# First raw-engine version of a pre-norm decoder layer: distance-gated causal attention, cross-attention and a routed-by-position expert FFN, with hand-placed semaphores

A Trainium2 kernel in raw Bass, reviewed for correctness before it was run.

## The reference

~~~python
import numpy as np
import jax
import jax.numpy as jnp
def _softmax(x, axis=-1):
    return jax.nn.softmax(x, axis=axis)
def _gelu(x):
    return jax.nn.gelu(x, approximate=True)
def _silu(x):
    return jax.nn.silu(x)
def _sigmoid(x):
    return jax.nn.sigmoid(x)
def _layernorm(x, axis=-1, eps=1e-05):
    m = jnp.mean(x, axis=axis, keepdims=True)
    v = jnp.var(x, axis=axis, keepdims=True)
    return (x - m) / jnp.sqrt(v + eps)
def _scatter_add(tgt, idx, src, axis=0):
    return tgt.at[idx].add(src)
def _segment_sum(src, seg, n):
    return jax.ops.segment_sum(src, seg, n)
kernel_name = 'mk_decoder_preln_d1_seqx_r8_1fac6d'
def setup_inputs(seed: int=0):
    np.random.seed(seed)
    _w = jnp.asarray
    def _rec_inputs():
        import jax
        import jax.numpy as jnp
        _rk = jax.random.key(seed)
        x = 0.0002417 + 0.9998 * jax.random.normal(jax.random.fold_in(_rk, 1), (4, 512, 128), jnp.float32)
        _lenS = 512 - jax.random.randint(jax.random.fold_in(_rk, 7), (4,), 0, max(1, 512 // 4) + 1, jnp.int32)
        _lenS2 = 77 - jax.random.randint(jax.random.fold_in(_rk, 8), (4,), 0, max(1, 77 // 4) + 1, jnp.int32)
        _ctx_1024P = jax.random.normal(jax.random.fold_in(_rk, 11), (4, 16, 128), jnp.float32)
        _ctx_1024c = jax.random.dirichlet(jax.random.fold_in(_rk, 511), 0.3 * jnp.ones((16,), jnp.float32), (4, 77))
        _ctx_1024t = jnp.einsum('bsk,bkd->bsd', _ctx_1024c, _ctx_1024P)
        _ctx_1024t = _ctx_1024t * jax.lax.rsqrt(jnp.mean(jnp.square(_ctx_1024t)) + 1e-12) * 0.953939
        ctx_1024 = 7.22013e-05 + 1.00017 * (_ctx_1024t + 0.3 * jax.random.normal(jax.random.fold_in(_rk, 611), (4, 77, 128), jnp.float32))
        return (x, ctx_1024)
    x, ctx_1024 = _rec_inputs()
    def _L0_attn_setup():
        import jax, jax.numpy as jnp
        import numpy as np
        B, N, D_IN, D_OUT, H = (2, 256, 128, 128, 16)
        HEAD_DIM = D_OUT // H
        key = jax.random.key(seed)
        ks = jax.random.split(key, 8)
        s = 0.02
        return {'x': jax.random.normal(ks[0], (B, N, D_IN), dtype=jnp.float32), 'Wq': jax.random.normal(ks[1], (D_IN, D_OUT), dtype=jnp.float32) * s, 'Wk': jax.random.normal(ks[2], (D_IN, D_OUT), dtype=jnp.float32) * s, 'Wv': jax.random.normal(ks[3], (D_IN, D_OUT), dtype=jnp.float32) * s, 'Wo': jax.random.normal(ks[4], (D_OUT, D_OUT), dtype=jnp.float32) * s, 'bo': jnp.zeros((D_OUT,), dtype=jnp.float32), 'w': jax.random.uniform(ks[5], (H,), dtype=jnp.float32), 'v': jax.random.uniform(ks[6], (H,), dtype=jnp.float32)}
    _L0_attn_all = _L0_attn_setup()
    _L0_attn_in = {k: v for k, v in _L0_attn_all.items() if k in ('Wq', 'Wk', 'Wv', 'Wo', 'bo', 'w', 'v')}
    del _L0_attn_all
    def _L0_xattn_setup():
        import jax, jax.numpy as jnp
        import numpy as np
        D_MODEL = 128
        B, S = (4, 256)
        key = jax.random.key(seed)
        ks = jax.random.split(key, 10)
        s = 1.0 / np.sqrt(D_MODEL)
        return {'k': jax.random.normal(ks[0], (B, S, D_MODEL), jnp.float32), 'v': jax.random.normal(ks[1], (B, S, D_MODEL), jnp.float32), 'q': jax.random.normal(ks[2], (B, S, D_MODEL), jnp.float32), 'Wk': jax.random.normal(ks[3], (D_MODEL, D_MODEL), jnp.float32) * s, 'Wv': jax.random.normal(ks[4], (D_MODEL, D_MODEL), jnp.float32) * s, 'bv': jnp.zeros((D_MODEL,), jnp.float32), 'Wq': jax.random.normal(ks[5], (D_MODEL, D_MODEL), jnp.float32) * s, 'bq': jnp.zeros((D_MODEL,), jnp.float32), 'Wo': jax.random.normal(ks[6], (D_MODEL, D_MODEL), jnp.float32) * s, 'bo': jnp.zeros((D_MODEL,), jnp.float32)}
    _L0_xattn_all = _L0_xattn_setup()
    _L0_xattn_in = {k: v for k, v in _L0_xattn_all.items() if k in ('Wk', 'Wv', 'bv', 'Wq', 'bq', 'Wo', 'bo')}
    del _L0_xattn_all
    def _L0_ffn_setup():
        import jax, jax.numpy as jnp
        import numpy as np
        MICRO_BATCHES = 2
        TOP_K = 2
        NUM_EXPERTS = 8
        B, S, D = (4, 512, 128)
        H = 4 * D
        key = jax.random.key(seed)
        ks = jax.random.split(key, 8)
        s = 0.02
        return {'x': jax.random.normal(ks[0], (B, S, D), jnp.float32), 'ln_scale': jnp.ones((D,), jnp.float32), 'ln_bias': jnp.zeros((D,), jnp.float32), 'attn_w': jax.random.normal(ks[1], (D, D), jnp.float32) * s, 'attn_b': jnp.zeros((D,), jnp.float32), 'gate_w': jax.random.normal(ks[2], (NUM_EXPERTS, D), jnp.float32) * s, 'w1': jax.random.normal(ks[3], (NUM_EXPERTS, D, H), jnp.float32) * s, 'b1': jnp.zeros((NUM_EXPERTS, H), jnp.float32), 'w2': jax.random.normal(ks[4], (NUM_EXPERTS, H, D), jnp.float32) * s, 'b2': jnp.zeros((NUM_EXPERTS, D), jnp.float32), 'next_w': jax.random.normal(ks[5], (D, D), jnp.float32) * s, 'next_b': jnp.zeros((D,), jnp.float32)}
    _L0_ffn_all = _L0_ffn_setup()
    _L0_ffn_in = {k: v for k, v in _L0_ffn_all.items() if k in ('ln_scale', 'ln_bias', 'attn_w', 'attn_b', 'gate_w', 'w1', 'b1', 'w2', 'b2', 'next_w', 'next_b')}
    del _L0_ffn_all
    return {'x': x, 'ctx_1024': ctx_1024, 'L0_attn_Wq': _L0_attn_in['Wq'], 'L0_attn_Wk': _L0_attn_in['Wk'], 'L0_attn_Wv': _L0_attn_in['Wv'], 'L0_attn_Wo': _L0_attn_in['Wo'], 'L0_attn_bo': _L0_attn_in['bo'], 'L0_attn_w': _L0_attn_in['w'], 'L0_attn_v': _L0_attn_in['v'], 'L0_xattn_Wk': _L0_xattn_in['Wk'], 'L0_xattn_Wv': _L0_xattn_in['Wv'], 'L0_xattn_bv': _L0_xattn_in['bv'], 'L0_xattn_Wq': _L0_xattn_in['Wq'], 'L0_xattn_bq': _L0_xattn_in['bq'], 'L0_xattn_Wo': _L0_xattn_in['Wo'], 'L0_xattn_bo': _L0_xattn_in['bo'], 'L0_ffn_ln_scale': _L0_ffn_in['ln_scale'], 'L0_ffn_ln_bias': _L0_ffn_in['ln_bias'], 'L0_ffn_attn_w': _L0_ffn_in['attn_w'], 'L0_ffn_attn_b': _L0_ffn_in['attn_b'], 'L0_ffn_gate_w': _L0_ffn_in['gate_w'], 'L0_ffn_w1': _L0_ffn_in['w1'], 'L0_ffn_b1': _L0_ffn_in['b1'], 'L0_ffn_w2': _L0_ffn_in['w2'], 'L0_ffn_b2': _L0_ffn_in['b2'], 'L0_ffn_next_w': _L0_ffn_in['next_w'], 'L0_ffn_next_b': _L0_ffn_in['next_b']}
def reference(x, ctx_1024, L0_attn_Wq, L0_attn_Wk, L0_attn_Wv, L0_attn_Wo, L0_attn_bo, L0_attn_w, L0_attn_v, L0_xattn_Wk, L0_xattn_Wv, L0_xattn_bv, L0_xattn_Wq, L0_xattn_bq, L0_xattn_Wo, L0_xattn_bo, L0_ffn_ln_scale, L0_ffn_ln_bias, L0_ffn_attn_w, L0_ffn_attn_b, L0_ffn_gate_w, L0_ffn_w1, L0_ffn_b1, L0_ffn_w2, L0_ffn_b2, L0_ffn_next_w, L0_ffn_next_b):
    import jax
    import jax.numpy as jnp
    def _L0_attn_ref(x, Wq, Wk, Wv, Wo, bo, w, v):
        import jax, jax.numpy as jnp
        import numpy as np
        B, N, D_IN, D_OUT, H = (2, 256, 128, 128, 16)
        HEAD_DIM = D_OUT // H
        b, n, _ = x.shape
        h = w.shape[0]
        hd = Wq.shape[1] // h
        def proj(W):
            return (x @ W).reshape(b, n, h, hd).transpose(0, 2, 1, 3)
        q, k, val = (proj(Wq), proj(Wk), proj(Wv))
        pos = jnp.arange(n)
        R = jnp.abs(pos[:, None] - pos[None, :]).astype(x.dtype)
        wv = w[:, None, None]
        vv = v[:, None, None]
        R_hat = (1.0 + jnp.exp(vv)) / (1.0 + jnp.exp(vv - wv * R))
        scores = jax.nn.relu(jnp.einsum('bhqd,bhkd->bhqk', q, k)) * R_hat[None]
        causal = jnp.triu(jnp.ones((n, n), dtype=bool), k=1)
        scores = jnp.where(causal[None, None], -jnp.inf, scores)
        attn = jax.nn.softmax(scores / np.sqrt(hd).astype(x.dtype), axis=-1)
        ctx = jnp.einsum('bhqk,bhkd->bhqd', attn, val)
        ctx = ctx.transpose(0, 2, 1, 3).reshape(b, n, h * hd)
        return ctx @ Wo + bo
    def _L0_xattn_ref(k, v, q, Wk, Wv, bv, Wq, bq, Wo, bo):
        import jax, jax.numpy as jnp
        import numpy as np
        D_MODEL = 128
        B, S = (4, 256)
        kp = jnp.einsum('bsd,ed->bse', k, Wk)
        vp = jnp.einsum('bsd,ed->bse', v, Wv) + bv
        qp = jnp.einsum('bsd,ed->bse', q, Wq) + bq
        scale = 1.0 / jnp.sqrt(jnp.float32(kp.shape[-1]))
        scores = jnp.einsum('bqd,bkd->bqk', qp, kp) * scale
        probs = jax.nn.softmax(scores, axis=-1)
        ctx = jnp.einsum('bqk,bkd->bqd', probs, vp)
        return jnp.einsum('bqd,ed->bqe', ctx, Wo) + bo
    def _L0_ffn_ref(x, ln_scale, ln_bias, attn_w, attn_b, gate_w, w1, b1, w2, b2, next_w, next_b):
        import jax, jax.numpy as jnp
        import numpy as np
        MICRO_BATCHES = 2
        TOP_K = 2
        NUM_EXPERTS = 8
        B, S, D = (4, 512, 128)
        H = 4 * D
        b, s, d = x.shape
        flat = x.reshape(b * s, d)
        mu = jnp.mean(flat, axis=-1, keepdims=True)
        var = jnp.mean((flat - mu) ** 2, axis=-1, keepdims=True)
        xn = (flat - mu) * jax.lax.rsqrt(var + 1e-05) * ln_scale + ln_bias
        x_attn = xn @ attn_w.T + attn_b + flat
        logits = x_attn @ gate_w.T
        _vals, _idx = jax.lax.top_k(logits, TOP_K)
        e = w1.shape[0]
        n = b * s // (MICRO_BATCHES * e)
        xe = x_attn.reshape(MICRO_BATCHES, e, n, d)
        h = jax.nn.gelu(jnp.einsum('mend,edh->menh', xe, w1) + b1[None, :, None, :], approximate=False)
        eo = jnp.einsum('menh,ehd->mend', h, w2) + b2[None, :, None, :]
        eo = eo.reshape(b * s, d)
        out = jax.nn.gelu(eo @ next_w.T + next_b, approximate=False)
        return out.reshape(b, s, d)
    x = x + _L0_attn_ref(_layernorm(x, axis=-1), L0_attn_Wq, L0_attn_Wk, L0_attn_Wv, L0_attn_Wo, L0_attn_bo, L0_attn_w, L0_attn_v)
    x = x + _L0_xattn_ref(ctx_1024, ctx_1024, _layernorm(x, axis=-1), L0_xattn_Wk, L0_xattn_Wv, L0_xattn_bv, L0_xattn_Wq, L0_xattn_bq, L0_xattn_Wo, L0_xattn_bo)
    x = x + _L0_ffn_ref(_layernorm(x, axis=-1), L0_ffn_ln_scale, L0_ffn_ln_bias, L0_ffn_attn_w, L0_ffn_attn_b, L0_ffn_gate_w, L0_ffn_w1, L0_ffn_b1, L0_ffn_w2, L0_ffn_b2, L0_ffn_next_w, L0_ffn_next_b)
    return x
_drawn_inputs = setup_inputs
def setup_inputs(seed=0):
    import zlib
    import numpy as np
    out = dict(_drawn_inputs(seed))
    spreads = {'L0_attn_bo': (0.0, 0.334),
     'L0_xattn_bv': (0.0, 0.284),
     'L0_xattn_bq': (0.0, 1.034),
     'L0_xattn_bo': (0.0, 0.393),
     'L0_ffn_ln_scale': (1.0, 0.6),
     'L0_ffn_ln_bias': (0.0, 0.8),
     'L0_ffn_attn_b': (0.0, 0.8),
     'L0_ffn_b1': (0.0, 0.8),
     'L0_ffn_b2': (0.0, 0.8),
     'L0_ffn_next_b': (0.0, 0.8)}
    factors = {'L0_attn_Wq': 8.0,
     'L0_attn_Wk': 8.0,
     'L0_attn_Wv': 8.0,
     'L0_attn_Wo': 8.0,
     'L0_attn_w': 8.0,
     'L0_attn_v': 8.0,
     'L0_ffn_attn_w': 8.0,
     'L0_ffn_w1': 8.0,
     'L0_ffn_w2': 8.0,
     'L0_ffn_next_w': 5.122}
    for name, (base, spread) in spreads.items():
        noise = np.random.default_rng([zlib.crc32(name.encode()), seed]).standard_normal(out[name].shape)
        drawn = base * np.exp(spread * noise) if base else spread * noise
        out[name] = jnp.asarray(drawn.astype(out[name].dtype))
    for name, factor in factors.items():
        out[name] = (out[name] * factor).astype(out[name].dtype)
    return out
~~~

## The kernel

A first version; none has passed the check yet.

The kernel runs the whole decoder layer in one launch, with five hand-written engine streams tied together by semaphores. Self-attention splits Q and K into three bf16 parts stacked along the contraction axis, so that one matmul gives near-fp32 scores. The distance gate is read through a reversed view of a skewed strip, and scores, transposes, exponentials and value products are pipelined over eight PSUM banks. The dense tail covers the output projections, cross-attention, three layer norms and the expert FFN, and reuses the gate and split buffers for FFN data.

~~~python
from contextlib import ExitStack
import concourse.bass as bass
from concourse import mybir
ALU = mybir.AluOpType
ACT = mybir.ActivationFunctionType
AX = mybir.AxisListType
F32 = mybir.dt.float32
BF16 = mybir.dt.bfloat16
P = 128
LN_EPS = 1e-5
Q_PART = (0, 0, 1, 0, 2, 1)
K_PART = (0, 1, 0, 2, 0, 1)
SLOTS = len(Q_PART)
ROW_B1, ROW_B2, ROW_XBQ, ROW_LN_SCALE, ROW_LN_BIAS, ROW_ATTN_B, VEC_ROWS = 0, 32, 40, 41, 42, 43, 44
def decoder_kernel(nc, x, ctx_1024, L0_attn_Wq, L0_attn_Wk, L0_attn_Wv, L0_attn_Wo, L0_attn_bo, L0_attn_w,
                   L0_attn_v, L0_xattn_Wk, L0_xattn_Wv, L0_xattn_bv, L0_xattn_Wq, L0_xattn_bq, L0_xattn_Wo,
                   L0_xattn_bo, L0_ffn_ln_scale, L0_ffn_ln_bias, L0_ffn_attn_w, L0_ffn_attn_b, L0_ffn_w1,
                   L0_ffn_b1, L0_ffn_w2, L0_ffn_b2, L0_ffn_next_w, L0_ffn_next_b, out):
    B, N, D = x.shape
    H = L0_attn_w.shape[0]
    HD = D // H
    CL = ctx_1024.shape[1]
    E, _, FF = L0_ffn_w1.shape
    QT = N // P
    T = B * QT
    FC = FF // P
    HG = 4
    G = H // HG
    UNITS = G * QT
    STEPS = UNITS * HG
    VW = HD + 1
    MB = T // E
    STRIP = N + P
    SCORE_SCALE = 1.0 / float(HD) ** 0.5
    X_SCALE = 1.0 / float(D) ** 0.5
    assert D == P and T % E == 0 and HG * 32 == P
    with ExitStack() as ctx:
        def sb(name, shape, dt=F32):
            return ctx.enter_context(nc.sbuf_tensor(name, shape, dt))
        def sem(name):
            return ctx.enter_context(nc.semaphore(name))
        strip_dram = nc.dram_tensor("strip_scratch", [H, STRIP], F32, kind="Internal").ap()
        stack_dram = nc.dram_tensor("stack_scratch", [B, 2, H, SLOTS, HD, N], BF16, kind="Internal").ap()
        bank = ctx.enter_context(nc.psum_tensor("bank", [P, 8, 512], F32))
        ident = sb("ident", [P, P])
        res = sb("res", [P, T, D])
        norm = sb("norm", [P, T, D])
        flat = sb("flat", [P, T, D])
        featA = sb("featA", [P, B, N])
        featB = sb("featB", [P, B, N])
        xat = sb("xat", [P, B, N])
        stats = sb("stats", [P, QT, 6])
        mv = sb("mv", [P, T, 2])
        rstd = sb("rstd", [P, T])
        mhalf = sb("mhalf", [P, QT])
        parts = sb("parts", [P, B, 2, 3, N], BF16)
        q_stack = sb("q_stack", [P, H // 2, N], BF16)
        k_stack = sb("k_stack", [P, H // 2, N], BF16)
        gate = sb("gate", [P, H, N])
        zbuf = sb("zbuf", [P, 4, N])
        probT = sb("probT", [P, 2 * HG, N])
        v_all = sb("v_all", [P, B, QT, H, VW])
        v_cur = sb("v_cur", [P, QT, H, VW])
        rowmax = sb("rowmax", [P, 4])
        o_sb = sb("o_sb", [P, 2, P])
        ctx_sum = sb("ctx_sum", [P, T, H, VW])
        ctx_rec = sb("ctx_rec", [P, T, H])
        wq = sb("wq", [P, D])
        wk = sb("wk", [P, D])
        wv = sb("wv", [P, D])
        wo = sb("wo", [P, D])
        raw_w = sb("raw_w", [P, 6, D])
        wT = sb("wT", [P, 6, D])
        XWK, XWV, XWQ, XWO, FAW, FNW = range(6)
        vecs = sb("vecs", [VEC_ROWS, P])
        vecT = sb("vecT", [P, VEC_ROWS])
        bo_b = sb("bo_b", [P, D])
        bv_b = sb("bv_b", [P, D])
        xbo_b = sb("xbo_b", [P, D])
        nb_b = sb("nb_b", [P, D])
        ctx_in = sb("ctx_in", [CL, B, D])
        ctxT = sb("ctxT", [P, B, CL])
        kpT = sb("kpT", [P, B, CL])
        vp = sb("vp", [CL, B, D])
        xmax = sb("xmax", [P, T])
        xsum = sb("xsum", [P, T])
        xrec = sb("xrec", [P, T])
        w1 = sb("w1", [P, E, FF])
        hw = sb("hw", [H, 8])
        dist = sb("dist", [H, N])
        strip = sb("strip", [H, STRIP])
        w2 = parts[:, :, :, :, :].rearrange("p b k r n -> p (b k r n)").bitcast(F32)[:, 0:E * FC * D].rearrange(
            "p (e c d) -> p e c d", e=E, c=FC)
        hid = gate[:, 0:4, :].rearrange("p a (c n) -> p (a c) n", c=2)
        eo = gate[:, 4:5, :].rearrange("p a (c n) -> p (a c) n", c=2)
        pre = gate[:, 5:6, :].rearrange("p a (c n) -> p (a c) n", c=2)
        act_out = gate[:, 6:7, :].rearrange("p a (c n) -> p (a c) n", c=2)
        y_out = gate[:, 7:8, :].rearrange("p a (c n) -> p (a c) n", c=2)
        ld_x = [sem(f"ld_x{b}") for b in range(B)]
        ld_hw, ld_proj, ld_vec, ld_raw, ld_bc, ld_ctx, ld_wo, ld_ffn = (
            sem(n) for n in ("ld_hw", "ld_proj", "ld_vec", "ld_raw", "ld_bc", "ld_ctx", "ld_wo", "ld_ffn"))
        pool_step, dve_step, act_step = sem("pool_step"), sem("dve_step"), sem("act_step")
        ident_ready, dist_ready, e_ready, strip_ready = (
            sem(n) for n in ("ident_ready", "dist_ready", "e_ready", "strip_ready"))
        negw_ready = sem("negw_ready")
        strip_written, gate_loaded = sem("strip_written"), sem("gate_loaded")
        ln_stats, ln_rstd, ln_done = sem("ln_stats"), sem("ln_rstd"), sem("ln_done")
        xnT_psum, xnT_ready = sem("xnT_psum"), sem("xnT_ready")
        qk_psum, qk_hi, qk_res, qk_mid, qk_lo = (
            sem(n) for n in ("qk_psum", "qk_hi", "qk_res", "qk_mid", "qk_lo"))
        v_psum, v_ready = sem("v_psum"), sem("v_ready")
        side_psum, side_ready = sem("side_psum"), sem("side_ready")
        biased = sem("biased")
        stack_written = sem("stack_written")
        stack_loaded = [sem(f"stack_loaded{g}") for g in range(G)]
        v_copied, o_zero = sem("v_copied"), sem("o_zero")
        score_ready, gated, shifted, turned, exped, masked, pv_done, o_copied, o_turned, ctx_saved = (
            sem(n) for n in ("score_ready", "gated", "shifted", "turned", "exped", "masked", "pv_done",
                             "o_copied", "o_turned", "ctx_saved"))
        d_psum = [sem(f"d_psum{i}") for i in range(10)]
        d_out = [sem(f"d_out{i}") for i in range(10)]
        xmax_ready = sem("xmax_ready")
        up_psum, hid_ready, down_psum, eo_ready, next_psum, pre_ready, act_ready, y_ready = (
            sem(n) for n in ("up_psum", "hid_ready", "down_psum", "eo_ready", "next_psum", "pre_ready",
                             "act_ready", "y_ready"))
        y_stored = [sem("y_stored0"), sem("y_stored1")]
        x_v = x.rearrange("b (q p) d -> b p q d", p=P)
        out_v = out.rearrange("b (q p) d -> p (b q) d", p=P)
        def steps():
            for s in range(STEPS):
                u = s // HG
                yield s, u, u // QT, u % QT, (u // QT) * HG + s % HG
        def ln(k, b):
            return k * B + b + 1
        block = ctx.enter_context(nc.Block())
        @block.sync
        def _(sp):
            sp.dma_start(res[:, 0:QT, :], x_v[0]).then_inc(ld_x[0], 16)
            sp.dma_start(hw[:, 0:1], L0_attn_w.rearrange("(h o) -> h o", o=1)).then_inc(ld_hw, 16)
            sp.dma_start(hw[:, 1:2], L0_attn_v.rearrange("(h o) -> h o", o=1)).then_inc(ld_hw, 16)
            for dst, src in ((wq, L0_attn_Wq), (wk, L0_attn_Wk), (wv, L0_attn_Wv)):
                sp.dma_start(dst[:, :], src).then_inc(ld_proj, 16)
            for b in range(1, B):
                sp.dma_start(res[:, b * QT:(b + 1) * QT, :], x_v[b]).then_inc(ld_x[b], 16)
            sp.dma_start(vecs[ROW_B1:ROW_B1 + E * FC, :],
                         L0_ffn_b1.rearrange("e (c p) -> (e c) p", p=P)).then_inc(ld_vec, 16)
            sp.dma_start(vecs[ROW_B2:ROW_B2 + E, :], L0_ffn_b2).then_inc(ld_vec, 16)
            for row, src in ((ROW_XBQ, L0_xattn_bq), (ROW_LN_SCALE, L0_ffn_ln_scale),
                             (ROW_LN_BIAS, L0_ffn_ln_bias), (ROW_ATTN_B, L0_ffn_attn_b)):
                sp.dma_start(vecs[row:row + 1, :], src.rearrange("(o d) -> o d", o=1)).then_inc(ld_vec, 16)
            for i, src in enumerate((L0_xattn_Wk, L0_xattn_Wv, L0_xattn_Wq, L0_xattn_Wo, L0_ffn_attn_w,
                                     L0_ffn_next_w)):
                sp.dma_start(raw_w[:, i, :], src).then_inc(ld_raw, 16)
            sp.dma_start(ctx_in[:, :, :], ctx_1024.rearrange("b s d -> s b d")).then_inc(ld_ctx, 16)
            for dst, src in ((bo_b, L0_attn_bo), (bv_b, L0_xattn_bv), (xbo_b, L0_xattn_bo),
                             (nb_b, L0_ffn_next_b)):
                sp.dma_start(dst[:, :], bass.AP(tensor=src.tensor, offset=0, ap=[[0, P], [1, D]])
                             ).then_inc(ld_bc, 16)
            sp.dma_start(wo[:, :], L0_attn_Wo).then_inc(ld_wo, 16)
            sp.wait_ge(strip_ready, 1)
            sp.dma_start(strip_dram, strip[:, :]).then_inc(strip_written, 16)
            sp.wait_ge(strip_written, 16)
            for g in range(G):
                sp.dma_start(gate[:, g * HG:(g + 1) * HG, :],
                             bass.AP(tensor=strip_dram.tensor, offset=g * HG * STRIP,
                                     ap=[[1, P], [STRIP, HG], [1, N]])).then_inc(gate_loaded, 16)
            def stack_batch(b, first):
                sp.wait_ge(qk_lo, b * 2 + 2)
                for qk, plan in ((0, Q_PART), (1, K_PART)):
                    for slot, part in enumerate(plan):
                        sp.dma_start(stack_dram[b, qk, :, slot, :, :], parts[:, b, qk, part, :]
                                     ).then_inc(stack_written, 16)
                sp.wait_ge(stack_written, b * (32 * SLOTS) + 32 * SLOTS)
                for g in range(G):
                    if not first:
                        sp.wait_ge(score_ready, b * STEPS - STEPS + (g + 1) * QT * HG)
                    for qk, dst in ((0, q_stack), (1, k_stack)):
                        for i in range(2):
                            h0 = g * HG + i
                            sp.dma_start(dst[64 * i:64 * i + SLOTS * HD, 2 * g:2 * g + 2, :],
                                         stack_dram[b, qk, h0:h0 + 3:2, :, :, :].rearrange("h s d t -> (s d) h t")
                                         ).then_inc(stack_loaded[g], 16)
            stack_batch(0, True)
            with sp.Fori(1, B) as b:
                stack_batch(b, False)
            sp.dma_start(w1[:, :, :], L0_ffn_w1.rearrange("e d f -> d e f")).then_inc(ld_ffn, 16)
            sp.dma_start(w2[:, :, :, :], L0_ffn_w2.rearrange("e (c p) d -> p e c d", p=P)).then_inc(ld_ffn, 16)
            for e in range(E):
                sp.wait_ge(y_ready, e + 1)
                sp.dma_start(out_v[:, e:T:E, :], y_out[:, e % 2, :].rearrange("p (m d) -> p m d", d=D)
                             ).then_inc(y_stored[e % 2], 16)
            for i in range(2):
                sp.wait_ge(y_stored[i], 16 * (E // 2))
        @block.gpsimd
        def _(pool):
            pool.memset(ident[:, :], 0.0).then_inc(pool_step, 1)
            pool.memset(mhalf[:, :], -0.5)
            pool.iota(dist[:, :], pattern=[[1, N]], base=0, channel_multiplier=0,
                      allow_small_or_imprecise_dtypes=True).then_inc(dist_ready, 1)
            pool.wait_ge(pool_step, 1)
            pool.affine_select(out=ident[:, :], in_=ident[:, :], compare_op=ALU.not_equal, fill=1.0, base=0,
                               pattern=[[-1, P]], channel_multiplier=1).then_inc(ident_ready, 1)
            steps_done = [1]
            def layer_norm_rstd(k, b):
                ts = slice(b * QT, (b + 1) * QT)
                pool.wait_ge(ln_stats, ln(k, b))
                pool.tensor_scalar(rstd[:, ts], mv[:, ts, 1], LN_EPS, 1.0, ALU.add, ALU.mult
                                   ).then_inc(pool_step, 1)
                steps_done[0] += 1
                pool.wait_ge(pool_step, steps_done[0])
                pool.tensor_tensor(rstd[:, ts], rstd[:, ts], mhalf[:, :], ALU.pow).then_inc(ln_rstd, 1)
            def low_part(i):
                b, qk = i // 2, i % 2
                pool.wait_ge(qk_mid, i + 1)
                pool.tensor_tensor(parts[:, b, qk, 2, :], zbuf[:, i % 4, :], parts[:, b, qk, 1, :],
                                   ALU.subtract).then_inc(qk_lo, 1)
            for b in range(B):
                layer_norm_rstd(0, b)
            for i in range(2 * B):
                low_part(i)
            pool.wait_ge(ld_bc, 64)
            for b in range(B):
                pool.wait_ge(ln_done, ln(0, b))
                for t in range(b * QT, (b + 1) * QT):
                    pool.tensor_tensor(res[:, t, :], res[:, t, :], bo_b[:, :], ALU.add).then_inc(biased, 1)
            with pool.Fori(0, B) as b:
                for u in range(UNITS):
                    g, qt = u // QT, u % QT
                    if qt == 0:
                        pool.wait_ge(v_ready, b + 1)
                        pool.wait_ge(pv_done, b * UNITS)
                        hs = slice(g * HG, (g + 1) * HG)
                        pool.tensor_copy(v_cur[:, :, hs, :].rearrange("p k h w -> p k (h w)"),
                                         v_all[:, b, :, hs, :].rearrange("p k h w -> p k (h w)")
                                         ).then_inc(v_copied, 1)
                    pool.wait_ge(exped, b * STEPS + HG * (u + 1))
                    diag = probT[:, (u % 2) * HG:(u % 2) * HG + HG, qt * P:(qt + 1) * P]
                    pool.affine_select(out=diag, in_=diag, compare_op=ALU.is_ge, fill=0.0, base=0,
                                       pattern=[[0, HG], [1, P]], channel_multiplier=-1).then_inc(masked, 1)
            for b in range(B):
                layer_norm_rstd(1, b)
            for b in range(B):
                pool.wait_ge(ln_done, ln(1, b))
                for t in range(b * QT, (b + 1) * QT):
                    pool.tensor_tensor(res[:, t, :], res[:, t, :], xbo_b[:, :], ALU.add).then_inc(biased, 1)
            for k in (2, 3):
                for b in range(B):
                    layer_norm_rstd(k, b)
        @block.scalar
        def _(act):
            def o_copy(b, u):
                act.wait_ge(pv_done, b * UNITS + u + 1)
                if u >= 2:
                    act.wait_ge(o_turned, b * UNITS + u - 1)
                nc.scalar.copy(o_sb[:, u % 2, :], bank[:, 6, 0:P]).then_inc(o_copied, 1)
            def ctx_save(b, u):
                g, qt = u // QT, u % QT
                act.wait_ge(o_turned, b * UNITS + u + 1)
                nc.scalar.copy(ctx_sum[:, b * QT + qt, g * HG:(g + 1) * HG, :],
                               bank[:, 7, 0:P].rearrange("p (h w) -> p h w", w=32)[:, :, 0:VW]
                               ).then_inc(ctx_saved, 1)
            act.wait_ge(ld_hw, 32)
            nc.scalar.activation(hw[:, 3:4], hw[:, 1:2], ACT.Exp)
            act.wait_ge(negw_ready, 1)
            act.wait_ge(dist_ready, 1)
            nc.scalar.activation(dist[:, :], dist[:, :], ACT.Exp, bias=hw[:, 1:2], scale=hw[:, 2:3]
                                 ).then_inc(e_ready, 1)
            def high_and_mid(i):
                b, qk = i // 2, i % 2
                act.wait_ge(qk_psum, i + 1)
                nc.scalar.copy(parts[:, b, qk, 0, :], bank[:, 2 + i % 4, :]).then_inc(qk_hi, 1)
            def mid(i):
                b, qk = i // 2, i % 2
                act.wait_ge(qk_res, i + 1)
                nc.scalar.copy(parts[:, b, qk, 1, :], zbuf[:, i % 4, :]).then_inc(qk_mid, 1)
            for b in range(B):
                act.wait_ge(xnT_psum, b + 1)
                nc.scalar.copy(featA[:, b, :], bank[:, b % 2, :]).then_inc(xnT_ready, 1)
                high_and_mid(2 * b)
                high_and_mid(2 * b + 1)
                mid(2 * b)
                mid(2 * b + 1)
            act.wait_ge(side_psum, 1)
            nc.scalar.copy(vecT[:, :], bank[:, 0, 0:VEC_ROWS]).then_inc(side_ready, 1)
            act.wait_ge(side_psum, 2)
            nc.scalar.copy(wT[:, 0:4, :].rearrange("p a d -> p (a d)"), bank[:, 1, :]).then_inc(side_ready, 1)
            act.wait_ge(side_psum, 3)
            nc.scalar.copy(wT[:, 4:6, :].rearrange("p a d -> p (a d)"), bank[:, 2, 0:2 * D]
                           ).then_inc(side_ready, 1)
            act.wait_ge(side_psum, 4)
            nc.scalar.copy(ctxT[:, :, :].rearrange("p b s -> p (b s)"), bank[:, 3, 0:B * CL]
                           ).then_inc(side_ready, 1)
            act.wait_ge(side_psum, 5)
            nc.scalar.copy(kpT[:, :, :].rearrange("p b s -> p (b s)"), bank[:, 4, 0:B * CL]
                           ).then_inc(side_ready, 1)
            with act.Fori(0, B) as b:
                for s, u, g, qt, h in steps():
                    n = (qt + 1) * P
                    act.wait_ge(turned, b * STEPS + s + 1)
                    if s % HG == 0:
                        act.wait_ge(pv_done, b * UNITS + max(u - 1, 0))
                    nc.scalar.activation(probT[:, (u % 2) * HG + s % HG, 0:n], bank[:, 4 + s % 2, 0:n],
                                         ACT.Exp).then_inc(exped, 1)
                    if s % HG == 2 and u >= 1:
                        o_copy(b, u - 1)
                    if s % HG == 3 and u >= 1:
                        ctx_save(b, u - 1)
                o_copy(b, UNITS - 1)
                ctx_save(b, UNITS - 1)
            for b in range(B):
                act.wait_ge(d_psum[1], b + 1)
                nc.scalar.copy(featA[:, b, :], bank[:, b, :]).then_inc(d_out[1], 1)
            for b in range(B):
                act.wait_ge(d_psum[3], b + 1)
                nc.scalar.copy(featA[:, b, :], bank[:, b, :]).then_inc(d_out[3], 1)
            for b in range(B):
                act.wait_ge(d_psum[4], b + 1)
                nc.scalar.activation(featB[:, b, :], bank[:, 4 + b, :], ACT.Identity,
                                     bias=vecT[:, ROW_XBQ:ROW_XBQ + 1]).then_inc(d_out[4], 1)
            for b in range(B):
                act.wait_ge(xmax_ready, b + 1)
                for q in range(QT):
                    t = b * QT + q
                    last = nc.scalar.activation(probT[:, HG + b, q * P:q * P + CL], bank[:, b, q * P:q * P + CL],
                                                ACT.Exp, bias=xmax[:, t:t + 1], scale=X_SCALE,
                                                accum_out=xsum[:, t:t + 1])
                last.then_inc(d_out[5], 1)
            for b in range(B):
                act.wait_ge(d_psum[7], b + 1)
                nc.scalar.copy(featA[:, b, :], bank[:, b, :]).then_inc(d_out[7], 1)
            for b in range(B):
                act.wait_ge(d_psum[8], b + 1)
                nc.scalar.activation(featB[:, b, :], bank[:, b, :], ACT.Identity,
                                     bias=vecT[:, ROW_LN_BIAS:ROW_LN_BIAS + 1],
                                     scale=vecT[:, ROW_LN_SCALE:ROW_LN_SCALE + 1]).then_inc(d_out[8], 1)
            for b in range(B):
                act.wait_ge(d_psum[9], b + 1)
                nc.scalar.activation(xat[:, b, :], bank[:, 4 + b, :], ACT.Identity,
                                     bias=vecT[:, ROW_ATTN_B:ROW_ATTN_B + 1]).then_inc(d_out[9], 1)
            for e in range(E + 2):
                if e < E:
                    for c in range(FC):
                        act.wait_ge(up_psum, e * FC + c + 1)
                        if e >= 2 and c == 0:
                            act.wait_ge(down_psum, e - 1)
                        nc.scalar.activation(hid[:, (e % 2) * FC + c, :],
                                             bank[:, 2 * (e % 2) + c // 2, (c % 2) * 256:(c % 2) * 256 + 256],
                                             ACT.Gelu, bias=vecT[:, ROW_B1 + e * FC + c:ROW_B1 + e * FC + c + 1]
                                             ).then_inc(hid_ready, 1)
                if e >= 2:
                    act.wait_ge(pre_ready, e - 1)
                    if e >= 4:
                        act.wait_ge(y_ready, e - 3)
                    nc.scalar.activation(act_out[:, e % 2, :], pre[:, e % 2, :], ACT.Gelu).then_inc(act_ready, 1)
        @block.vector
        def _(dve):
            chain = [0]
            def link(ins):
                chain[0] += 1
                ins.then_inc(dve_step, 1)
                dve.wait_ge(dve_step, chain[0])
            def layer_norm_stats(k, b):
                for q in range(QT):
                    last = dve.bn_stats(stats[:, q, :], res[:, b * QT + q, :] if k < 3 else flat[:, b * QT + q, :])
                link(last)
                for q in range(QT):
                    last = dve.bn_aggr(mv[:, b * QT + q, :], stats[:, q, :])
                last.then_inc(ln_stats, 1)
                dve.wait_ge(ln_stats, ln(k, b))
            def layer_norm_apply(k, b):
                src, dst = (res, norm) if k < 2 else (res, flat) if k == 2 else (flat, norm)
                dve.wait_ge(ln_rstd, ln(k, b))
                for q in range(QT):
                    t = b * QT + q
                    last = dve.tensor_scalar(dst[:, t, :], src[:, t, :], mv[:, t, 0:1], rstd[:, t:t + 1],
                                             ALU.subtract, ALU.mult)
                last.then_inc(ln_done, 1)
            dve.memset(strip[:, 0:P - 1], 0.0)
            dve.memset(strip[:, STRIP - 1:STRIP], 0.0)
            dve.memset(v_all[:, :, :, :, HD:VW].rearrange("p b k h w -> p (b k h w)"), 1.0)
            dve.memset(bank[:, 6, 0:P], 0.0).then_inc(o_zero, 1)
            dve.wait_ge(ld_hw, 32)
            dve.tensor_scalar(hw[:, 2:3], hw[:, 0:1], -1.0, None, ALU.mult).then_inc(negw_ready, 1)
            dve.wait_ge(ld_x[0], 16)
            layer_norm_stats(0, 0)
            for b in range(B):
                if b + 1 < B:
                    dve.wait_ge(ld_x[b + 1], 16)
                    layer_norm_stats(0, b + 1)
                layer_norm_apply(0, b)
                if b == 0:
                    dve.wait_ge(e_ready, 1)
                    link(dve.tensor_scalar(hw[:, 4:5], hw[:, 3:4], 1.0, SCORE_SCALE, ALU.add, ALU.mult))
                    link(dve.tensor_scalar(dist[:, :], dist[:, :], 1.0, None, ALU.add))
                    link(dve.reciprocal(dist[:, :], dist[:, :]))
                    dve.tensor_scalar(strip[:, P - 1:P - 1 + N], dist[:, :], hw[:, 4:5], None, ALU.mult
                                      ).then_inc(strip_ready, 1)
            for b in range(B):
                for qk in range(2):
                    i = 2 * b + qk
                    dve.wait_ge(qk_hi, i + 1)
                    if i >= 4:
                        dve.wait_ge(qk_lo, i - 3)
                    dve.tensor_tensor(zbuf[:, i % 4, :], bank[:, 2 + i % 4, :], parts[:, b, qk, 0, :],
                                      ALU.subtract).then_inc(qk_res, 1)
                dve.wait_ge(v_psum, b + 1)
                dve.tensor_copy(v_all[:, b, :, :, 0:HD].rearrange("p k h w -> p (k h) w"),
                                bank[:, 7, :].rearrange("p (k h w) -> p (k h) w", h=H, w=HD)
                                ).then_inc(v_ready, 1)
            dve.wait_ge(side_psum, 6)
            dve.wait_ge(ld_bc, 64)
            dve.tensor_tensor(vp[:, :, :], bank[0:CL, 5, :].rearrange("p (b d) -> p b d", d=D),
                              bv_b[0:CL, :].rearrange("p (o d) -> p o d", o=1).to_broadcast([CL, B, D]),
                              ALU.add).then_inc(side_ready, 1)
            dve.wait_ge(qk_lo, 2 * B)
            with dve.Fori(0, B) as b:
                def shift(s, n):
                    dve.wait_ge(gated, b * STEPS + s + 1)
                    dve.tensor_scalar(zbuf[:, s % 4, 0:n], zbuf[:, s % 4, 0:n], 0.0, rowmax[:, s % 4:s % 4 + 1],
                                      ALU.max, ALU.subtract).then_inc(shifted, 1)
                for s, u, g, qt, h in steps():
                    n = (qt + 1) * P
                    dve.wait_ge(score_ready, b * STEPS + s + 1)
                    if s >= 4:
                        dve.wait_ge(turned, b * STEPS + s - 3)
                    dve.wait_ge(gate_loaded, 16 * G)
                    dve.tensor_tensor_reduce(zbuf[:, s % 4, 0:n], bank[:, s % 4, 0:n],
                                             gate[:, h, 0:n][:, ::-1], 1.0, 0.0, ALU.mult, ALU.max,
                                             rowmax[:, s % 4:s % 4 + 1]).then_inc(gated, 1)
                    if s >= 1:
                        shift(s - 1, (((s - 1) // HG) % QT + 1) * P)
                shift(STEPS - 1, N)
            dve.wait_ge(ctx_saved, B * UNITS)
            link(dve.reciprocal(ctx_rec[:, :, :], ctx_sum[:, :, :, HD]))
            for b in range(B):
                ts = slice(b * QT, (b + 1) * QT)
                dve.tensor_tensor(norm[:, ts, :].rearrange("p t (h w) -> p (t h) w", w=HD),
                                  ctx_sum[:, ts, :, 0:HD].rearrange("p t h w -> p (t h) w"),
                                  ctx_rec[:, ts, :].rearrange("p t (h o) -> p (t h) o", o=1
                                                              ).to_broadcast([P, QT * H, HD]),
                                  ALU.mult).then_inc(d_out[0], 1)
            for b in range(B):
                ts = slice(b * QT, (b + 1) * QT)
                dve.wait_ge(d_psum[2], b + 1)
                dve.wait_ge(biased, T)
                link(dve.tensor_tensor(res[:, ts, :], bank[:, 4 + b, :].rearrange("p (t d) -> p t d", d=D),
                                       res[:, ts, :], ALU.add))
                layer_norm_stats(1, b)
            for b in range(B):
                layer_norm_apply(1, b)
            for b in range(B):
                ts = slice(b * QT, (b + 1) * QT)
                dve.wait_ge(d_psum[5], b + 1)
                link(dve.tensor_reduce(xmax[:, ts], bank[:, b, :].rearrange("p (t k) -> p t k", k=P)[:, :, 0:CL],
                                       AX.X, ALU.max))
                dve.tensor_scalar(xmax[:, ts], xmax[:, ts], -X_SCALE, None, ALU.mult).then_inc(xmax_ready, 1)
            for b in range(B):
                dve.wait_ge(d_psum[6], b + 1)
                dve.tensor_copy(probT[0:CL, b, :], bank[0:CL, 4 + b, :]).then_inc(d_out[6], 1)
            dve.wait_ge(d_out[5], B)
            link(dve.reciprocal(xrec[:, :], xsum[:, :]))
            dve.wait_ge(biased, 2 * T)
            for b in range(B):
                dve.wait_ge(d_out[2], b + 1)
                for q in range(QT):
                    t = b * QT + q
                    last = dve.scalar_tensor_tensor(out=res[:, t, :], in0=bank[:, 4 + b, q * P:(q + 1) * P],
                                                    scalar=xrec[:, t:t + 1], in1=res[:, t, :],
                                                    op0=ALU.mult, op1=ALU.add)
                link(last)
                layer_norm_stats(2, b)
            for b in range(B):
                layer_norm_apply(2, b)
                dve.wait_ge(ln_done, ln(2, b))
                layer_norm_stats(3, b)
            for b in range(B):
                layer_norm_apply(3, b)
            for e in range(E + 2):
                if e >= 1 and e - 1 < E:
                    f = e - 1
                    dve.wait_ge(down_psum, f + 1)
                    if f >= 2:
                        dve.wait_ge(next_psum, f - 1)
                    dve.tensor_scalar(eo[:, f % 2, :], bank[:, 4 + f % 2, 0:256],
                                      vecT[:, ROW_B2 + f:ROW_B2 + f + 1], None, ALU.add).then_inc(eo_ready, 1)
                    dve.wait_ge(next_psum, f + 1)
                    if f >= 2:
                        dve.wait_ge(act_ready, f - 1)
                    dve.tensor_tensor(pre[:, f % 2, :].rearrange("p (m d) -> p m d", d=D),
                                      bank[:, 6 + f % 2, 0:256].rearrange("p (m d) -> p m d", d=D),
                                      nb_b[:, :].rearrange("p (o d) -> p o d", o=1).to_broadcast([P, MB, D]),
                                      ALU.add).then_inc(pre_ready, 1)
                if e >= 2:
                    f = e - 2
                    dve.wait_ge(act_ready, f + 1)
                    if f >= 2:
                        dve.wait_ge(y_stored[f % 2], 16 * (f // 2))
                    dve.tensor_tensor(y_out[:, f % 2, :].rearrange("p (m d) -> p m d", d=D),
                                      act_out[:, f % 2, :].rearrange("p (m d) -> p m d", d=D),
                                      res[:, f:T:E, :], ALU.add).then_inc(y_ready, 1)
        @block.tensor
        def _(pe):
            mm, turn = nc.tensor.matmul, nc.tensor.transpose
            pe.wait_ge(ident_ready, 1)
            pe.wait_ge(ld_proj, 48)
            for b in range(B):
                pe.wait_ge(ln_done, ln(0, b))
                if b >= 2:
                    pe.wait_ge(xnT_ready, b - 1)
                for q in range(QT):
                    last = turn(bank[:, b % 2, q * P:(q + 1) * P], norm[:, b * QT + q, :], ident[:, :])
                last.then_inc(xnT_psum, 1)
                pe.wait_ge(xnT_ready, b + 1)
                for i, w in ((2 * b, wq), (2 * b + 1, wk)):
                    if i >= 4:
                        pe.wait_ge(qk_res, i - 3)
                    mm(bank[:, 2 + i % 4, :], w[:, :], featA[:, b, :], start=True, stop=True).then_inc(qk_psum, 1)
                if b >= 1:
                    pe.wait_ge(v_ready, b)
                for q in range(QT):
                    last = mm(bank[:, 7, q * P:(q + 1) * P], featA[:, b, q * P:(q + 1) * P], wv[:, :],
                              start=True, stop=True)
                last.then_inc(v_psum, 1)
            pe.wait_ge(ld_vec, 96)
            pe.wait_ge(xnT_ready, B)
            turn(bank[:, 0, 0:VEC_ROWS], vecs[:, :], ident[0:VEC_ROWS, 0:VEC_ROWS]).then_inc(side_psum, 1)
            pe.wait_ge(ld_raw, 96)
            for i in range(4):
                last = turn(bank[:, 1, i * P:(i + 1) * P], raw_w[:, i, :], ident[:, :])
            last.then_inc(side_psum, 1)
            pe.wait_ge(qk_res, 2 * B)
            for i in range(2):
                last = turn(bank[:, 2, i * P:(i + 1) * P], raw_w[:, 4 + i, :], ident[:, :])
            last.then_inc(side_psum, 1)
            pe.wait_ge(ld_ctx, 16)
            for b in range(B):
                last = turn(bank[:, 3, b * CL:(b + 1) * CL], ctx_in[:, b, :], ident[0:CL, 0:CL])
            last.then_inc(side_psum, 1)
            pe.wait_ge(side_ready, 4)
            mm(bank[:, 4, 0:B * CL], wT[:, XWK, :], ctxT[:, :, :].rearrange("p b s -> p (b s)"),
               start=True, stop=True).then_inc(side_psum, 1)
            for b in range(B):
                last = mm(bank[0:CL, 5, b * P:(b + 1) * P], ctxT[:, b, :], wT[:, XWV, :], start=True, stop=True)
            last.then_inc(side_psum, 1)
            pe.wait_ge(side_ready, 6)
            pe.wait_ge(v_ready, B)
            pe.wait_ge(o_zero, 1)
            with pe.Fori(0, B) as b:
                plan = list(steps())
                def scores(s):
                    _, u, g, qt, h = plan[s]
                    n, i, j = (qt + 1) * P, h % 2, h // 2
                    if s % (QT * HG) == 0:
                        pe.wait_ge(stack_loaded[g], b * 64 + 64)
                    pe.wait_ge(gated, b * STEPS + max(s - 3, 0))
                    r = slice(64 * i, 64 * i + SLOTS * HD)
                    mm(bank[:, s % 4, 0:n], q_stack[r, j, qt * P:(qt + 1) * P], k_stack[r, j, 0:n],
                       start=True, stop=True).then_inc(score_ready, 1)
                def turn_step(s):
                    qt = plan[s][3]
                    pe.wait_ge(shifted, b * STEPS + s + 1)
                    pe.wait_ge(exped, b * STEPS + max(s - 1, 0))
                    for k in range(qt + 1):
                        last = turn(bank[:, 4 + s % 2, k * P:(k + 1) * P], zbuf[:, s % 4, k * P:(k + 1) * P],
                                    ident[:, :])
                    last.then_inc(turned, 1)
                def values(u):
                    g, qt = u // QT, u % QT
                    pe.wait_ge(masked, b * UNITS + u + 1)
                    pe.wait_ge(o_copied, b * UNITS + u)
                    if qt == 0:
                        pe.wait_ge(v_copied, b * G + g + 1)
                    for k in range(qt + 1):
                        for i in range(HG):
                            last = mm(bank[32 * i:32 * i + VW, 6, 0:P], v_cur[:, k, g * HG + i, :],
                                      probT[:, (u % 2) * HG + i, k * P:(k + 1) * P],
                                      start=(k == 0), stop=(k == qt))
                    last.then_inc(pv_done, 1)
                def turn_context(u):
                    pe.wait_ge(o_copied, b * UNITS + u + 1)
                    pe.wait_ge(ctx_saved, b * UNITS + u)
                    turn(bank[:, 7, 0:P], o_sb[:, u % 2, :], ident[:, :]).then_inc(o_turned, 1)
                for s in range(3):
                    scores(s)
                for s in range(STEPS):
                    if s + 3 < STEPS:
                        scores(s + 3)
                    if s >= 1:
                        turn_step(s - 1)
                    if s % HG == 3 and s > HG:
                        values(s // HG - 1)
                    if s % HG == 0 and s > HG:
                        turn_context(s // HG - 2)
                turn_step(STEPS - 1)
                turn_context(UNITS - 2)
                values(UNITS - 1)
                turn_context(UNITS - 1)
            for b in range(B):
                pe.wait_ge(d_out[0], b + 1)
                for q in range(QT):
                    last = turn(bank[:, b, q * P:(q + 1) * P], norm[:, b * QT + q, :], ident[:, :])
                last.then_inc(d_psum[1], 1)
            pe.wait_ge(ld_wo, 16)
            for b in range(B):
                pe.wait_ge(d_out[1], b + 1)
                for q in range(QT):
                    last = mm(bank[:, 4 + b, q * P:(q + 1) * P], featA[:, b, q * P:(q + 1) * P], wo[:, :],
                              start=True, stop=True)
                last.then_inc(d_psum[2], 1)
            for b in range(B):
                pe.wait_ge(ln_done, ln(1, b))
                for q in range(QT):
                    last = turn(bank[:, b, q * P:(q + 1) * P], norm[:, b * QT + q, :], ident[:, :])
                last.then_inc(d_psum[3], 1)
            for b in range(B):
                pe.wait_ge(d_out[3], b + 1)
                mm(bank[:, 4 + b, :], wT[:, XWQ, :], featA[:, b, :], start=True, stop=True).then_inc(d_psum[4], 1)
            for b in range(B):
                pe.wait_ge(d_out[4], b + 1)
                for q in range(QT):
                    last = mm(bank[:, b, q * P:q * P + CL], featB[:, b, q * P:(q + 1) * P], kpT[:, b, :],
                              start=True, stop=True)
                last.then_inc(d_psum[5], 1)
            for b in range(B):
                pe.wait_ge(d_out[5], b + 1)
                for q in range(QT):
                    last = turn(bank[0:CL, 4 + b, q * P:(q + 1) * P], probT[:, HG + b, q * P:q * P + CL],
                                ident[:, :])
                last.then_inc(d_psum[6], 1)
            for b in range(B):
                pe.wait_ge(d_out[6], b + 1)
                mm(bank[:, b, :], vp[:, b, :], probT[0:CL, b, :], start=True, stop=True).then_inc(d_psum[7], 1)
            for b in range(B):
                pe.wait_ge(d_out[7], b + 1)
                for q in range(QT):
                    last = mm(bank[:, 4 + b, q * P:(q + 1) * P], featA[:, b, q * P:(q + 1) * P], wT[:, XWO, :],
                              start=True, stop=True)
                last.then_inc(d_out[2], 1)
            for b in range(B):
                pe.wait_ge(ln_done, ln(3, b))
                for q in range(QT):
                    last = turn(bank[:, b, q * P:(q + 1) * P], norm[:, b * QT + q, :], ident[:, :])
                last.then_inc(d_psum[8], 1)
            for b in range(B):
                pe.wait_ge(d_out[8], b + 1)
                mm(bank[:, 4 + b, :], wT[:, FAW, :], featB[:, b, :], start=True, stop=False,
                   skip_group_check=True)
                for q in range(QT):
                    last = mm(bank[:, 4 + b, q * P:(q + 1) * P], flat[:, b * QT + q, :], ident[:, :],
                              start=False, stop=(q == QT - 1), skip_group_check=True)
                last.then_inc(d_psum[9], 1)
            pe.wait_ge(ld_ffn, 32)
            pe.wait_ge(d_out[9], B)
            xat_v = xat[:, :, :].rearrange("p b n -> p (b n)").rearrange("p (m e n) -> p e m n", m=MB, n=P)
            for e in range(E + 2):
                if e < E:
                    for c in range(FC):
                        if e >= 2 and c % 2 == 0:
                            pe.wait_ge(hid_ready, (e - 2) * FC + c + 2)
                        mm(bank[:, 2 * (e % 2) + c // 2, (c % 2) * 256:(c % 2) * 256 + 256],
                           w1[:, e, c * P:(c + 1) * P], xat_v[:, e], start=True, stop=True).then_inc(up_psum, 1)
                if e >= 1 and e - 1 < E:
                    f = e - 1
                    if f >= 2:
                        pe.wait_ge(eo_ready, f - 1)
                    for c in range(FC):
                        pe.wait_ge(hid_ready, f * FC + c + 1)
                        last = mm(bank[:, 4 + f % 2, 0:256], w2[:, f, c, :], hid[:, (f % 2) * FC + c, :],
                                  start=(c == 0), stop=(c == FC - 1))
                    last.then_inc(down_psum, 1)
                    pe.wait_ge(eo_ready, f + 1)
                    if f >= 2:
                        pe.wait_ge(pre_ready, f - 1)
                    for m in range(MB):
                        last = mm(bank[:, 6 + f % 2, m * P:(m + 1) * P], eo[:, f % 2, m * P:(m + 1) * P],
                                  wT[:, FNW, :], start=True, stop=True)
                    last.then_inc(next_psum, 1)
_INS = ['x', 'ctx_1024', 'L0_attn_Wq', 'L0_attn_Wk', 'L0_attn_Wv', 'L0_attn_Wo', 'L0_attn_bo', 'L0_attn_w',
        'L0_attn_v', 'L0_xattn_Wk', 'L0_xattn_Wv', 'L0_xattn_bv', 'L0_xattn_Wq', 'L0_xattn_bq', 'L0_xattn_Wo',
        'L0_xattn_bo', 'L0_ffn_ln_scale', 'L0_ffn_ln_bias', 'L0_ffn_attn_w', 'L0_ffn_attn_b', 'L0_ffn_w1',
        'L0_ffn_b1', 'L0_ffn_w2', 'L0_ffn_b2', 'L0_ffn_next_w', 'L0_ffn_next_b']
def kernel(**inputs):
    import numpy as _np
    import concourse.bacc as _bacc
    from concourse import mybir as _mybir
    from concourse.bass_utils import run_bass_kernel_spmd as _run
    nc = _bacc.Bacc("TRN2", target_bir_lowering=False, num_devices=1)
    arrays, args = {}, []
    for name in _INS:
        a = _np.ascontiguousarray(inputs[name])
        arrays[f"in_{name}"] = a
        args.append(nc.dram_tensor(f"in_{name}", a.shape, _mybir.dt.from_np(a.dtype), kind="ExternalInput").ap())
    shape = tuple(inputs["x"].shape)
    args.append(nc.dram_tensor("out_x", shape, _mybir.dt.float32, kind="ExternalOutput").ap())
    decoder_kernel(nc, *args)
    r = _run(nc, [arrays], core_ids=[0])
    return r.results[0]["out_x"]
~~~

## The check

The check is the build for the chip, then a run in the instruction-level simulator with its race detector on. The run must end, and the outputs must be finite and agree with the reference within bounds. The ways it can end:

A. it passes
B. a data race: two accesses to the same memory (SBUF, PSUM or DRAM) that nothing orders, a PSUM bank conflict among them
C. a semaphore race: a wait that different increments can meet, or an increment or clear that is not ordered with a wait and can change what the wait sees
D. deadlock or hang: instructions wait on each other for ever, whether the build finds the cycle, the simulator stops, or the run times out
E. NaN or inf turns up in an output or on the way
F. wrong values: finite, but they differ from the reference by more than the check allows
G. a read of memory that was never written or still holds another tile's data, or an access out of bounds
H. the build refuses the kernel: no space, an operand or instruction that the hardware rules do not allow, or a check of the builder such as low-precision accumulation
I. the chip stops the program with an error

## The review, before the run

**FFN up-projection, PSUM banks 0-3 (least trusted).** PE writes `bank[:, 2 * (e % 2) + c // 2, (c % 2) * 256:(c % 2) * 256 + 256]` and increments `up_psum` after every `c`. Two values of `c` therefore share a bank.

For e=0, the c=0 matmul fills bank 0 columns 0:256 and raises `up_psum` to 1. ACT waits `up_psum, e * FC + c + 1`, which is 1, and starts the Gelu read of bank 0. PE's next instruction is the c=1 matmul into bank 0 columns 256:512, on the same 128 partitions. Its only possible guard is `if e >= 2 and c % 2 == 0`, which is false for c=1 at every e.

Nothing orders that write against ACT's read. The same holds for c=3 in bank 1, and for each of the eight experts. The reuse wait `(e - 2) * FC + c + 2` covers both halves of the older round, but not the pair inside the current round. The bytes are disjoint, but the Trainium skill's PSUM page says a TensorE write and a ScalarE access collide per bank and quadrant whatever the columns. Values would come out right in a byte-level model; a bank-level race check reports it.

**Other PSUM handoffs.**
- Scores use `bank[:, s % 4]` and wait `gated >= b*64 + s - 3`, so step s-4 has been read. Safe.
- Transposes use bank 4+s%2 and wait `exped >= s-1`. Safe.
- Bank 6 waits `o_copied`; bank 7 waits `ctx_saved`. Both signal once per full unit. Safe.
- The QK banks are read by ACT, then by DVE after `qk_hi`; PE reuses them after `qk_res`. Safe.
- The dense stages signal once per bank after the last matmul. Down and next use one bank per expert parity, with `eo_ready` and `pre_ready`. Safe.

**SBUF reuse.**
- `zbuf` for s<4 of batch b>=1 has no `turned` wait. However, `score_ready >= b*64+s+1` comes from a PE matmul issued after the previous batch's `turn_step(63)`. PE completes in order, so this is closed.
- `o_sb` for u<2 is closed the same way through `pv_done`.
- `probT` waits `pv_done >= b*16 + u - 1`; `v_cur` waits `pv_done >= b*16`. Safe.
- `w2` over `parts` loads after the last `stack_written` wait (192 per batch, 768 total). `hid` and its neighbours over `gate` come after all gating. Safe.
- `q_stack`/`k_stack` reload waits `score_ready >= (b-1)*64 + (g+1)*16`. Safe.

**Semaphore counts.** `ld_vec` and `ld_raw` reach 96, `ld_bc` 64, and `stack_loaded[g]` 64 per batch. `side_ready` has two incrementing engines, but DVE's comes after `side_psum` 6, so PE's wait for 4 sees only ACT. Store semaphores are split by slot.

**Deadlock.** ACT's `o_copy(u-1)` after step 4u+2 needs `values(u-1)` at PE iteration 4u+3, which follows `turn_step(4u+2)`. The batch tail and the FFN rotation (up e, down e-1, act and y e-2) also progress.

**Indices and numerics.** The reversed gate reads strip index p+n-1-c, giving distance q-k, and future keys hit the zero prefix. `affine_select` removes them after Exp, and every row keeps a term equal to 1. The six split pairs cover products down to about 2^-24. Expert tokens map to t = m*8+e, as in the reference.

**Unwritten reads.** Bank 6 is zeroed before the 9-row outputs, and stack rows 48-63 are never read. Safe.

**Build.** SBUF totals about 209.8 kB per partition, under the roughly 208 KiB (212,992 bytes) that the skill's SBUF page gives as usable. Small doubts remain over the `[:, ::-1]` view, the 3-D against 2-D shapes in the stack DMA, and flattening a size-1 strided axis in the `v_all` memset.

A 0.20, B 0.57, C 0.03, D 0.04, E 0.02, F 0.04, G 0.02, H 0.07, I 0.01

Forecast: B

## The result

The version failed with a data race.

~~~text
PsumBankConflict: PSUM bank conflict (core 0): Activation READ(bank) and the earlier PE WRITE(bank) both use PSUM bank 0, partitions 0-31, and nothing orders them: the earlier instruction is PE instruction #1798 and engine Activation is only synchronized with PE instructions through #1797. Two engines may not access one 2048-byte PSUM bank within the same 32-partition quadrant at the same time, reads included and whether or not their bytes overlap (here partitions 0-127 on PE and 0-127 on Activation): the bank is one single-ported RAM per partition and the hardware does not arbitrate. On trn2 the NEFF runs to completion and NRT reports TRAINIUM_NC_ERROR_TYPE_PSUM_COLLISION (NRT_EXEC_COMPLETED_WITH_ERR, code 1004), a colliding read can return corrupted data and a colliding Activation or DVE write is mostly dropped; measured for every pairing of a PE write, an Activation read or write and a DVE read or write in one block, clean across quadrants and across banks. Order the two with a semaphore wait, or put them on different banks. (neuron-cc's scheduler fences such pairs, in a pass concourse does not run; Tile serializes the accesses to each PSUM bank.)
Prior Instruction I-3359 :  PE Matmult out=[dt.float32@bank_set+256:[[4096, 128], [1, 256]]] in=[dt.float32@xat_set:[[2048, 128], [1024, 2], [1, 128]], dt.float32@w1_set+128:[[4096, 128], [1, 128]]] start_tensor_calc=True stop_tensor_calc=True tile_size=(128, 128) tile_position=(0, 0)  update:S[up_psum]++1
Current Instruction I-1199 : ACT Activation wait:S[up_psum]>=1 out=[dt.float32@gate_set:[[8192, 128], [1, 256]]] in=[dt.float32@bank_set:[[4096, 128], [1, 256]], dt.float32@vecT_set:[[44, 128], [1, 1]], 1, 0] func=ActivationFunctionType.Gelu  update:S[hid_ready]++1
~~~

## The repair

A later version passed the same check. Against the failing version:

~~~diff
--- before.py
+++ after.py
@@ -119,6 +119,7 @@
                              "o_copied", "o_turned", "ctx_saved"))
         d_psum = [sem(f"d_psum{i}") for i in range(10)]
         d_out = [sem(f"d_out{i}") for i in range(10)]
+        dve_passed, pool_passed = sem("dve_passed"), sem("pool_passed")
         xmax_ready = sem("xmax_ready")
         up_psum, hid_ready, down_psum, eo_ready, next_psum, pre_ready, act_ready, y_ready = (
             sem(n) for n in ("up_psum", "hid_ready", "down_psum", "eo_ready", "next_psum", "pre_ready",
@@ -132,6 +133,8 @@
                 yield s, u, u // QT, u % QT, (u // QT) * HG + s % HG
         def ln(k, b):
             return k * B + b + 1
+        def hold(eng, passed):
+            eng.sem_inc(passed, 1)
         block = ctx.enter_context(nc.Block())
         @block.sync
         def _(sp):
@@ -234,6 +237,7 @@
                                          v_all[:, b, :, hs, :].rearrange("p k h w -> p k (h w)")
                                          ).then_inc(v_copied, 1)
                     pool.wait_ge(exped, b * STEPS + HG * (u + 1))
+                    hold(pool, pool_passed)
                     diag = probT[:, (u % 2) * HG:(u % 2) * HG + HG, qt * P:(qt + 1) * P]
                     pool.affine_select(out=diag, in_=diag, compare_op=ALU.is_ge, fill=0.0, base=0,
                                        pattern=[[0, HG], [1, P]], channel_multiplier=-1).then_inc(masked, 1)
@@ -340,7 +344,7 @@
             for e in range(E + 2):
                 if e < E:
                     for c in range(FC):
-                        act.wait_ge(up_psum, e * FC + c + 1)
+                        act.wait_ge(up_psum, e * FC + c // 2 * 2 + 2)
                         if e >= 2 and c == 0:
                             act.wait_ge(down_psum, e - 1)
                         nc.scalar.activation(hid[:, (e % 2) * FC + c, :],
@@ -413,6 +417,7 @@
                               bv_b[0:CL, :].rearrange("p (o d) -> p o d", o=1).to_broadcast([CL, B, D]),
                               ALU.add).then_inc(side_ready, 1)
             dve.wait_ge(qk_lo, 2 * B)
+            dve.wait_ge(gate_loaded, 16 * G)
             with dve.Fori(0, B) as b:
                 def shift(s, n):
                     dve.wait_ge(gated, b * STEPS + s + 1)
@@ -423,7 +428,7 @@
                     dve.wait_ge(score_ready, b * STEPS + s + 1)
                     if s >= 4:
                         dve.wait_ge(turned, b * STEPS + s - 3)
-                    dve.wait_ge(gate_loaded, 16 * G)
+                    hold(dve, dve_passed)
                     dve.tensor_tensor_reduce(zbuf[:, s % 4, 0:n], bank[:, s % 4, 0:n],
                                              gate[:, h, 0:n][:, ::-1], 1.0, 0.0, ALU.mult, ALU.max,
                                              rowmax[:, s % 4:s % 4 + 1]).then_inc(gated, 1)
~~~

## Which parts matter

Each of these was run through the same check:

- only the part of the repair at lines 122 to 122 (from `xmax_ready = sem("xmax_ready")`) of the failing version: failed with a data race, as before
- only the part of the repair at lines 135 to 135 (from `block = ctx.enter_context(nc.Block())`) of the failing version: failed with a data race, as before
- only the part of the repair at lines 343 to 343 (from `act.wait_ge(up_psum, e * FC + c + 1)`) of the failing version: passed the check
- only the part of the repair at lines 416 to 416 (from `with dve.Fori(0, B) as b:`) of the failing version: failed with a data race, as before

## Why

**The fault.** It lies in the FFN up-projection, between PE and ACT. PE writes chunk `c` of expert `e` to `bank[:, 2 * (e % 2) + c // 2, (c % 2) * 256:(c % 2) * 256 + 256]` and raises `up_psum` after each chunk. Chunks 0 and 1 share one PSUM bank, and chunks 2 and 3 share the next. ACT waited with `act.wait_ge(up_psum, e * FC + c + 1)`, which is enough for the chunk it reads but, for an even `c`, says nothing of the other chunk in the same bank.

**The message, counted out.** The PE operand is `w1_set+128` and the output is `bank_set+256`. `w1` holds 8 × 512 = 4096 elements per partition, so offset 128 is e=0, c=1. Offset 256 in `bank` is bank 0, columns 256:512. The ACT operand starts at offset 0 of `bank_set` and waits `S[up_psum]>=1`, so it is the e=0, c=0 Gelu.

The order of events is as follows.
1. PE finishes the c=0 matmul, #1797 in the message's count, and `up_psum` becomes 1.
2. ACT's wait for 1 is met, so ACT is synchronized with PE only through #1797.
3. PE's next matmul, #1798, is c=1 into the other half of bank 0. The only wait in that PE loop body before the matmul is `pe.wait_ge(hid_ready, (e - 2) * FC + c + 2)`. It stands under `if e >= 2 and c % 2 == 0`, so it is skipped here.
4. Nothing orders the ACT read of bank 0 against the PE write to bank 0.

The columns are disjoint, but the check works by bank and 32-partition quadrant, so it reports the pair. By the same arithmetic, every expert has two such pairs: the c=0 read with the c=1 write, and the c=2 read with the c=3 write. That makes sixteen over the eight experts. Only the first was reported.

**What removes it.** The repair changes the ACT wait to `act.wait_ge(up_psum, e * FC + c // 2 * 2 + 2)`. For c=0 and c=1 this is 4e+2. For c=2 and c=3 it is 4e+4. Both matmuls into a bank are now complete before either half is read.

The opposite direction was already closed. At `e >= 2`, PE waits for `hid_ready` of (e-2)·4+2 before it writes the first bank of the pair, and (e-2)·4+4 before the second. Those counts cover both reads of the older round. The new wait cannot close a cycle within a pair, because PE waits for nothing between its even and odd chunk.

This is a cure: it adds real order between the two engines. The run with only this line passed.

**What has nothing to do with it.** The added semaphores `dve_passed` and `pool_passed`, the `hold` helper, and the `gate_loaded` wait ahead of the DVE loop each failed alone with the same kind of race. The two `hold` calls inside the loops, and the removal of the `gate_loaded` wait from the DVE loop, were not run alone. They are not needed to pass this check, since the one-line run passed without them. Nothing in the diff waits on either new semaphore.

**Not settled.** No run shows the output values of the failing version. Moving the two chunks to separate banks would be another possible repair. It is not run, and banks 4-7 are already in use by the down and next projections.

## On a chip

Yes, it can do harm: the Trainium skill's PSUM page reports that on trn2 a TensorE write overlapping a ScalarE read in one bank and quadrant raises `PSUM_COLLISION` (status 1004) even on disjoint columns, and that colliding reads mostly return wrong data, which here would feed `hid`. Whether the two accesses overlap in time in this kernel was not run on a chip.

## The review in hindsight

The review named the fault and chose the right letter. The deciding step was to ask what could hold back the odd chunk: "Its only possible guard is `if e >= 2 and c % 2 == 0`, which is false for c=1 at every e." Before that it had counted `up_psum` to 1 and noticed that PE's next write goes to the other half of the bank ACT is reading, so it judged the pair by bank and not by bytes.

It also separated this from the reuse wait, which does cover both halves of the older round. Its clearing of the other PSUM handoffs and of the loop-carried buffers agrees with the run in which the single changed wait passed the check.

## What to carry to other kernels

When several matmuls fill parts of one PSUM bank in the same quadrants and each raises the semaphore, check that a consumer on another engine is ordered against every one of those writes, not just the one for the part it reads; the repair here waits for the last of them. Check both directions by bank and 32-partition quadrant: the reader against later writes of the same round, and the next round's write against all reads of the old one. A reuse wait that covers the older round does not order the pair inside the current round.
